# A change to a kernel

A Trainium2 kernel in raw Bass. Each change is traced through the code before it is run; then its result is given, and at the end why.

## The inputs

From the reference program:

~~~python
kernel_name = 'mk_vit_tower_cls_d1_tok_img512_d41d87'
~~~

The reference program's inputs, by name, type and shape:

~~~text
x: float32 [16, 32, 32, 29]
cls_tok: float32 [1, 1, 512]
L0_tok_W: float32 [29, 512]
L0_attn_log_lambda: float32 [128]
L0_attn_B: float32 [128, 512]
L0_attn_C: float32 [512, 128]
L0_attn_log_dt: float32 []
L0_ffn_Wa: float32 [3, 160, 160]
L0_ffn_ba: float32 [3, 160]
L0_ffn_Ws: float32 [3, 160, 160]
L0_ffn_bs: float32 [3, 160]
~~~

## The kernel

This version passes the check below. Parts that the changes do not touch are left out, as marked.

~~~python
import math
from contextlib import ExitStack
import numpy as np
import concourse.bass as bass
from concourse import mybir
F32 = mybir.dt.float32
F32R = mybir.dt.float32r
ALU = mybir.AluOpType
ACT = mybir.ActivationFunctionType
AX = mybir.AxisListType
def position_table(seq_len, d_model):
    position = np.arange(seq_len, dtype=np.float32)[:, None]
    div_term = np.exp(np.arange(0, d_model, 2, dtype=np.float32) * (-math.log(10000.0) / d_model))
    pe = np.zeros((seq_len, d_model), dtype=np.float32)
    pe[:, 0::2] = np.sin(position * div_term)
    pe[:, 1::2] = np.cos(position * div_term)
    return pe
def after(eng, sem, count):
    if isinstance(count, int) and count <= 0:
        return
    eng.wait_ge(sem, count)
SU_CENTRED, SU_BW, SU_CLSVE, SU_CLSN, SU_PARTS, SU_PE, SU_VAR, SU_CLST, SU_CLSU, SU_H, SU_ALL = (
    6, 7, 10, 15, 19, 27, 28, 29, 30, 31, 32)
TS_W, TS_C, TS_R, TS_PE, TS_CLST, TS_CLSU, TS_FFN, TS_CLSH = 1, 2, 3, 3, 12, 13, 14, 15
SA_ROOT, SA_C, SA_EXP, SA_REM, SA_FFN = 3, 4, 14, 15, 17
IDENT, CONSTS = 4, 21
def vit_layer(nc, x, cls_tok, tok_w, log_lambda, B, C, log_dt, Wa, ba, Ws, bs, pe, out):
    P = 128
    BATCH, GRID_H, GRID_W, F = x.shape
    D = tok_w.shape[1]
    NS = B.shape[0]
    TOK = GRID_H * GRID_W
    TPG = 4
    GT = TPG * P
    TILES = TOK // P
    GROUPS = BATCH * TOK // GT
    DC = D // P
    BLK = 32
    NB = P // BLK
    RG = NS + BLK
    GE = Wa.shape[1]
    REM = GE - P
    EPS = 1e-5
    HALF = 0.5
    NIB_A, OPC_ADD, ALU_LO, OP_START = 0, 25, 16, 10
    IN_OP = OP_START + OPC_ADD
    X_OP = 80 + OPC_ADD
    FIELDS, NIB = 4, 16
    YC = X_OP + 2
    RESULT = 100
    OUT_LO, CARRY, RES_END = 128, 160, 192
    LO_ROW = 8
    NFEAT = 9
    KF = 2 * 2 * NFEAT
    MAGIC = 1.5 * 2.0 ** 23
# ... lines 56 to 59 left out
    with ctx:
        def sb(name, shape, dt=F32):
            return ctx.enter_context(nc.sbuf_tensor(name, shape, dt))
        def sem(name):
            return ctx.enter_context(nc.semaphore(name))
        ident = sb("ident", [P, P])
# ... lines 66 to 74 left out
        CT = sb("CT", [P, D])
        w_feat = sb("w_feat", [KF, 8, P], F32R)
        w2_main = sb("w2_main", [P, 2, P])
        w2_main_rem = sb("w2_main_rem", [P, 2, REM])
        w2_rem_main = sb("w2_rem_main", [P, 2, P])
        w2_rem = sb("w2_rem", [P, P])
# ... lines 81 to 98 left out
        BW = sb("BW", [P, DC, RG])
# ... lines 100 to 110 left out
        top1 = sb("top1", [P, 2, GE])
        bot1 = sb("bot1", [REM, 2, GE])
        diag1 = sb("diag1", [P, P])
        spread1 = sb("spread1", [P, 2, P])
        top0 = sb("top0", [P, 2, GE])
        rem0 = sb("rem0", [P, GE])
        bias_main = sb("bias_main", [P, 2, 2])
        bias_rem = sb("bias_rem", [P, 2])
        zf = sb("zf", [P, 8, 2, NFEAT])
        zr = sb("zr", [P, 8, 2, 2, NFEAT], F32R)
# ... lines 121 to 128 left out
        stateT_cls = sb("stateT_cls", [P, P])
# ... lines 130 to 154 left out
        both = sb("both", [P, TPG, 2])
# ... lines 156 to 174 left out
        bank = [ctx.enter_context(nc.psum_tensor(f"bank{n}", [P, 512], F32)) for n in range(8)]
# ... lines 176 to 180 left out
        ld_b, ld_w, ld_c, ld_lam, ld_cls = (sem(n) for n in ("ld_b", "ld_w", "ld_c", "ld_lam", "ld_cls"))
        ld_pe = [sem(f"ld_pe{n}") for n in range(TILES // 2)]
        ld_f1, ld_f0, ld_f3 = sem("ld_f1"), sem("ld_f0"), sem("ld_f3")
        zeroed = sem("zeroed")
        const_step = sem("const_step")
        su_v = sem("su_v")
        su_a = sem("su_a")
        su_tp = sem("su_tp")
        su_t = sem("su_t")
        clip_step = sem("clip_step")
        decay_ready = sem("decay_ready")
        spread_done = sem("spread_done")
        x_loaded = [sem("x_loaded0"), sem("x_loaded1")]
        x_hi = sem("x_hi")
        x_split, xT_ready, xT_copied = sem("x_split"), sem("xT_ready"), sem("xT_copied")
        u_ready, var_read, state_read = sem("u_ready"), sem("var_read"), sem("state_read")
        v1 = [sem(f"v1_{n}") for n in range(8)]
        sd1_ready = sem("sd1_ready")
        state_scaled, scan_ready, carry_ready, stateT_ready = sem("state_scaled"), sem("scan_ready"), sem("carry_ready"), sem("stateT_ready")
        h_ready = [sem(f"h_ready{c}") for c in range(TPG)]
        h_added = [sem(f"h_added{c}") for c in range(TPG)]
        h_stat, h_aggr = sem("h_stat"), sem("h_aggr")
        v2 = [sem(f"v2_{n}") for n in range(5)]
        ve2_ready, sd2_ready, scale_ready = sem("ve2_ready"), sem("sd2_ready"), sem("scale_ready")
        y_done, hits_done, max_done, pos_done, op_hi_done, marks_done, both_done, masks_done, feat_done = (
# ... lines 206 to 216 left out
        def load_x(eng, g, row, par):
            after(eng, x_split, g - 2)
            after(eng, v1[1], g - 2)
            eng.dma_start(x_in[:, par, :, :], xf[bass.ds(row, GT), :].rearrange("(c p) f -> p c f", p=P)
                          ).then_inc(x_loaded[par], 16)
        def store(eng, g, b, half, par):
            after(eng, o_done, g + 1)
            eng.dma_start(out[b, 1 + half * GT:1 + (half + 1) * GT, :].rearrange("(c p) d -> p c d", p=P),
                          o_sb[:, par, :, :]).then_inc(o_stored[par], 16)
        @block.sync
        def _(sp):
# ... lines 228 to 231 left out
            for c in range(0, TILES, 2):
                sp.dma_start(pe_sb[:, c:c + 2, :], pe[c * P:(c + 2) * P, :].rearrange("(c p) d -> p c d", p=P)
                             ).then_inc(ld_pe[c // 2], 16)
            sp.dma_start(cls_sb[:, :], cls_tok[0, :, :].to_broadcast([P, D])).then_inc(ld_cls, 16)
            load_x(sp, 1, 0, 1)
            load_x(sp, 2, GT, 0)
            sp.wait_ge(zeroed, 4)
            for m, (w, bb) in enumerate(pipes):
                sp.dma_start(top1[:, m, :], w[1, 0:P, :]).then_inc(ld_f1, 16)
                sp.dma_start(bot1[:, m, :], w[1, P:GE, :]).then_inc(ld_f1, 16)
                sp.dma_start(top0[:, m, :], w[0, 0:P, :]).then_inc(ld_f0, 16)
                sp.dma_start(bias_main[:, :, m:m + 1], bb[0:2, 0:P].rearrange("l (p o) -> p l o", o=1),
                             allow_slow_non_contiguous=True).then_inc(ld_f0, 16)
            for q in range(2):
                for m, (w, bb) in enumerate(pipes):
# ... lines 247 to 285 left out
        def _(pool):
# ... lines 287 to 289 left out
            g.memset(tri[:, :], 1.0).then_inc(const_step, 1)
            g.memset(diag1[:, :], 0.0).then_inc(zeroed, 1)
            g.memset(w3[:, :, :], 0.0).then_inc(zeroed, 1)
            g.memset(b3[:, :], 0.0).then_inc(zeroed, 1)
            pool.wait_ge(const_step, 2)
            g.affine_select(out=ident[:, :], in_=ident[:, :], compare_op=ALU.not_equal, fill=1.0, base=0,
                            pattern=[[-1, P]], channel_multiplier=1).then_inc(const_step, 1)
# ... lines 297 to 303 left out
            g.memset(x_parts[:, :, :, :, :].bitcast(F32), 0.0).then_inc(const_step, 1)
            g.memset(zf[:, :, :, :], 0.0).then_inc(const_step, 1)
            g.memset(spread1[:, :, :], 0.0).then_inc(const_step, 1)
            g.memset(ones4[:, :], 1.0).then_inc(const_step, 1)
            g.memset(feat_rows[:, :, :].bitcast(F32), 0.0).then_inc(const_step, 1)
            g.memset(pick_hi[:, :], 0.0).then_inc(const_step, 1)
            g.memset(pick_lo[:, :], 0.0).then_inc(const_step, 1)
            for k in range(3):
                pool.wait_ge(const_step, CONSTS - 6 + 2 * k)
                for pick, base in ((pick_hi, REM * k), (pick_lo, REM * k + LO_ROW)):
                    g.affine_select(out=pick[:, :], in_=pick[:, :], compare_op=ALU.not_equal, fill=1.0, base=-base,
                                    pattern=[[-1, 6]], channel_multiplier=1).then_inc(const_step, 1)
            pool.wait_ge(const_step, CONSTS)
            def split_x(n, par):
                after(pool, x_loaded[par], 16 * n["load"])
                after(pool, xT_ready, n["g"] - 2)
                parts, xin = x_parts[:, par, :, :, :], x_in[:, par, :, :]
                g.tensor_tensor(parts[:, :, 0, 0:F], xin, ones4[:, :].unsqueeze(2).to_broadcast([P, TPG, F]), ALU.mult).then_inc(x_hi, 1)
                g.tensor_copy(parts[:, :, 2, 0:F], xin).then_inc(x_hi, 1)
                after(pool, x_hi, 2 * n["g"])
                g.tensor_tensor(parts[:, :, 1, 0:F], xin, parts[:, :, 0, 0:F].bitcast(F32), ALU.subtract)
                g.tensor_tensor(parts[:, :, 3, 0:F], xin, parts[:, :, 0, 0:F].bitcast(F32), ALU.subtract
                                ).then_inc(x_split, 1)
            pool.wait_ge(su_a, 2)
            g.tensor_scalar(ld_col[:, :], ll_col[:, 0:1], ll_col[:, 1:2], -1.0, ALU.mult, ALU.mult).then_inc(clip_step, 1)
            g.tensor_scalar(ld_row[:, :], ll_row[:, :], ll_col[:, 1:2], -1.0, ALU.mult, ALU.mult).then_inc(clip_step, 1)
            pool.wait_ge(clip_step, 2)
            for c in range(TILES):
                g.tensor_scalar(inv_decay[:, c, :], ld_row[:, :], t_col[:, c:c + 1], -30.0, ALU.mult, ALU.max
                                ).then_inc(clip_step, 1)
            g.tensor_scalar(decayT[:, :], t_row[:, :], ld_col[:, 0:1], -30.0, ALU.mult, ALU.max).then_inc(clip_step, 1)
            pool.wait_ge(clip_step, 3 + TILES)
            g.tensor_scalar(inv_decay[:, :, :], inv_decay[:, :, :], 0.0, None, ALU.min).then_inc(clip_step, 1)
            g.tensor_scalar(decayT[:, :], decayT[:, :], 0.0, None, ALU.min).then_inc(clip_step, 1)
            split_x(dict(g=1, load=1), 1)
            split_x(dict(g=2, load=1), 0)
            pool.wait_ge(su_a, SA_EXP)
            g.tensor_scalar(inv_decay[:, :, :], inv_decay[:, :, :], 1e6, None, ALU.min).then_inc(decay_ready, 1)
            split_x(dict(g=3, load=2), 1)
            split_x(dict(g=4, load=2), 0)
            def write_result(s, par, nt):
                n, T = s + 1, slice(0, nt)
                pool.wait_ge(p3[5], n)
                g.tensor_tensor(active2[:, T], active[:, par, T], active[:, par, T], ALU.add).then_inc(p3[7], 1)
                pool.wait_ge(p3[7], n)
                g.tensor_tensor(is_hot2[:, T, :, :].rearrange("p c o k -> p c (o k)"),
                                is_hot[:, T, :, :].rearrange("p c o k -> p c (o k)"),
                                active2[:, T].unsqueeze(2).to_broadcast([P, nt, 2 * NIB]), ALU.mult).then_inc(p3[6], 1)
                pool.wait_ge(p3[6], n)
                pool.wait_ge(o_scaled, n)
                lo, hi = o_sb[:, par, T, OUT_LO:CARRY], o_sb[:, par, T, CARRY]
                g.tensor_tensor(lo, lo, is_hot2[:, T, :, :].rearrange("p c o k -> p c (o k)"), ALU.add)
                g.tensor_tensor(hi, hi, carry_out[:, T], ALU.add).then_inc(o_done, 1)
# ... lines 357 to 367 left out
        def _(act):
            a = nc.scalar
            act.dma_start(ll_col[:, 0:1], log_lambda.unsqueeze(1)).then_inc(ld_lam, 16)
            act.dma_start(ll_row[:, :], log_lambda.unsqueeze(0).to_broadcast([P, NS])).then_inc(ld_lam, 16)
            act.dma_start(ll_col[:, 1:2], log_dt.unsqueeze(0).to_broadcast([P, 1])).then_inc(ld_lam, 16)
            act.dma_start(C_sb[:, :, :], C.rearrange("(c p) n -> p c n", p=P)).then_inc(ld_c, 16)
            act.wait_ge(ld_lam, 48)
            a.activation(ll_col[:, :], ll_col[:, :], ACT.Exp).then_inc(su_a, 1)
            a.activation(ll_row[:, :], ll_row[:, :], ACT.Exp).then_inc(su_a, 1)
            act.wait_ge(su_v, SU_CLSVE)
            a.activation(cls_sd[:, :], cls_ve[:, :], ACT.Sqrt).then_inc(su_a, 1)
            act.wait_ge(su_t, TS_C)
            a.copy(CT[:, :], bank[3][:, :]).then_inc(su_a, 1)
            for c in range(TILES):
                act.wait_ge(su_tp, c + 1)
                if c >= 2:
                    act.wait_ge(su_t, TS_PE + c - 1)
                a.copy(peT[:, c % 2, :], bank[4 + c % 2][:, :]).then_inc(su_a, 1)
            act.wait_ge(clip_step, 5 + TILES)
            a.activation(decayT[:, :], decayT[:, :], ACT.Exp).then_inc(su_a, 1)
            a.activation(inv_decay[:, :, :], inv_decay[:, :, :], ACT.Exp, scale=-1.0).then_inc(su_a, 1)
            def copy_featT(s):
                n = P if isinstance(s, int) and s == 0 else GT
                act.wait_ge(featT_ready, s + 1)
                a.copy(featT[:, 0:n], ps_T[0:KF, 0:n]).then_inc(featT_copied, 1)
            def relu(s, k):
                n = P if isinstance(s, int) and s == 0 else GT
                act.wait_ge(f_ready[k], s + 1)
                dst = hid1[:, k, 0:n] if k < 5 else hid2[:, k - 5, 0:n]
                a.activation(dst, ps_f[k % 2][:, 0:n], ACT.Relu, bias=bias_rem[:, 1:2] if k == 7 else 0.0
                             ).then_inc(f_relu[k], 1)
            def copy_y3T(s):
                n = P if isinstance(s, int) and s == 0 else GT
                act.wait_ge(y3_parts, s + 1)
                after(act, y3_split, s)
                a.activation(y3_hi[:, 0:n], ps_small[0:3 * REM, 0:n], ACT.Identity, bias=b3_lo[:, 0:1],
                             scale=lo_row[:, 0:1]).then_inc(y3_rounded, 1)
            def copy_xT(g, par):
                act.wait_ge(xT_ready, g)
                after(act, h_ready[TPG - 1], g - 2)
                a.copy(xT[:, par, :], ps_T[:, :]).then_inc(xT_copied, 1)
            def sqrt1(g):
                act.wait_ge(v1[3], g)
                a.activation(sd1[:, :], ve1[:, :], ACT.Sqrt).then_inc(sd1_ready, 1)
            def sqrt2(g, nt):
                act.wait_ge(ve2_ready, g + 1)
                a.activation(sd2[:, 0:nt], ve2[:, 0:nt], ACT.Sqrt).then_inc(sd2_ready, 1)
            def scale_out(s, par, tiles, nstore, last):
                act.wait_ge(scale_ready, s + 1)
                after(act, o_stored[par], 16 * nstore)
                for c in tiles:
                    ins = a.activation(o_sb[:, par, c, :], h1[:, par, c, :], ACT.Identity,
                                       bias=out_bias[:, par, c:c + 1], scale=out_scale[:, par, c:c + 1])
                if last:
                    ins.then_inc(o_scaled, 1)
            def step(s, par, nstore, x_part=True, early=True, mid=True):
                cls = isinstance(s, int) and s == 0
                relu(s, 0)
                relu(s, 1)
                relu(s, 2)
                relu(s, 3)
                if early:
                    sqrt1(s + 2)
                relu(s, 4)
                scale_out(s, par, range(1 if cls else 2), nstore, cls)
                if mid:
                    sqrt2(s + 1, TPG)
                relu(s, 5)
                if not cls:
                    scale_out(s, par, range(2, TPG), nstore, True)
                relu(s, 6)
                if x_part:
                    copy_xT(s + 3, 1 - par)
                relu(s, 7)
                if mid:
                    copy_featT(s + 1)
                copy_y3T(s)
            a.activation(sd1[:, 0:1], cls_ve[:, :], ACT.Sqrt)
            copy_xT(1, 1)
            act.wait_ge(su_t, TS_FFN)
            a.copy(w2_rem_main[:, :, :], bank[4][:, 0:2 * P].rearrange("p (m k) -> p m k", m=2)).then_inc(su_a, 1)
            a.copy(w_feat[:, 0:4, :], bank[6][0:KF, :].rearrange("p (m k) -> p m k", m=4)).then_inc(su_a, 1)
            a.copy(w_feat[:, 4:8, :], bank[7][0:KF, :].rearrange("p (m k) -> p m k", m=4)).then_inc(su_a, 1)
            sqrt1(1)
            sqrt2(0, 1)
            copy_xT(2, 0)
            copy_featT(0)
            act.wait_ge(ld_f0, 16 * 12)
            act.wait_ge(l3_step, 4)
            step(0, 0, 0)
            step(1, 1, 0)
            step(2, 0, 1)
            with act.Fori(1, BATCH - 2) as b:
                step(2 * b + 1, 1, b)
                step(2 * b + 2, 0, b + 1)
            step(GROUPS - 3, 1, BATCH - 2)
            step(GROUPS - 2, 0, BATCH - 1, x_part=False)
            step(GROUPS - 1, 1, BATCH - 1, x_part=False, early=False)
            step(GROUPS, 0, BATCH, x_part=False, early=False, mid=False)
        @block.vector
        def _(dve):
            v = nc.vector
            done = [0]
            def su(ins):
                done[0] += 1
                ins.then_inc(su_v, 1)
                dve.wait_ge(su_v, done[0])
            dve.wait_ge(ld_b, 16)
            su(v.reduce_sum(mean_b[:, :], B_sb[:, :], axis=AX.X))
# ... lines 477 to 482 left out
            assert done[0] == SU_CENTRED
            dve.wait_ge(su_t, TS_W)
            v.tensor_copy(BW[:, :, 0:NS], bank[0][:, :].rearrange("p (c k) -> p c k", c=DC))
            v.tensor_copy(BW[:, :, NS:RG], bank[1][:, :].rearrange("p (c k) -> p c k", c=DC)[:, :, 0:BLK])
# ... lines 487 to 492 left out
            assert done[0] == SU_CLSVE
            dve.wait_ge(su_a, SA_ROOT)
            su(v.reciprocal(cls_r[:, 0:1], cls_sd[:, :]))
            su(v.tensor_tensor(cls_r[:, 1:2], cls_r[:, 0:1], cls_r[:, 0:1], ALU.mult))
# ... lines 497 to 502 left out
            v.tensor_tensor(w_x[64:P, :], W4[64:P, :], w_hi[64:P, :].bitcast(F32), ALU.subtract)
            dve.wait_ge(su_t, TS_R)
            su(v.tensor_copy(r_all[:, :], bank[2][:, 0:RG]))
            v.tensor_copy(r_hi[:, :], r_all[:, :])
# ... lines 507 to 509 left out
            for c in range(TILES):
                dve.wait_ge(ld_pe[c // 2], 16)
                v.bn_stats(stat_pe[:, c, :], pe_sb[:, c, :])
                dve.wait_ge(su_t, TS_PE + c + 1)
                v.tensor_copy(pe_state[:, c, :], bank[6 + c % 2][:, 0:NS])
                su(v.tensor_scalar(pe_var[:, c, :], bank[6 + c % 2][:, NS:RG], 2.0, None, ALU.mult))
            assert done[0] == SU_PE
            for c in range(TILES):
                ins = v.bn_aggr(var_pe[:, c, :], stat_pe[:, c, :])
            su(ins)
            assert done[0] == SU_VAR
            dve.wait_ge(su_t, TS_CLST)
            su(v.tensor_copy(clsT[:, :], bank[0][:, :]))
            assert done[0] == SU_CLST
            dve.wait_ge(const_step, CONSTS)
            dve.wait_ge(ld_f1, 16 * 8)
            dve.wait_ge(ld_f0, 16 * 12)
            for q in range(2):
                for m in range(2):
                    k, r = 2 * q + m, slice(REM * (2 * q + m), REM * (2 * q + m + 1))
                    v.tensor_copy(spread1[:, q, REM * k:REM * (k + 1)], top1[:, m, P:GE])
                    v.tensor_copy(zf[:, k, m, q:q + 3:2], top0[:, m, 0:2])
                    v.tensor_copy(zf[:, k, m, 4:8].rearrange("p (o d) -> p o d", d=2),
                                  top0[:, m, IN_OP:IN_OP + 2].unsqueeze(2).to_broadcast([P, 2, 2]))
                    v.tensor_copy(zf[:, k, m, 8:9], bias_main[:, 0, m:m + 1])
                    v.tensor_copy(zf[:, 5 + q, m, 8:9], bias_main[:, 1, m:m + 1])
                    v.tensor_copy(zf[r, 4, m, q:q + 3:2], rem0[r, 0:2])
                    v.tensor_copy(zf[r, 4, m, 4:8].rearrange("p (o d) -> p o d", d=2),
                                  rem0[r, IN_OP:IN_OP + 2].unsqueeze(2).to_broadcast([REM, 2, 2]))
                    v.tensor_copy(zf[r, 4, m, 8:9], bias_rem[r, 0:1])
                    v.tensor_copy(zf[r, 7, m, 8:9], bias_rem[r, 1:2]).then_inc(spread_done, 1)
            dve.wait_ge(spread_done, 4)
            v.tensor_copy(zr[:, :, :, 0, :], zf[:, :, :, :]).then_inc(spread_done, 1)
            dve.wait_ge(spread_done, 5)
            v.tensor_tensor(zr[:, :, :, 1, :], zf[:, :, :, :], zr[:, :, :, 0, :].bitcast(F32),
                            ALU.subtract).then_inc(spread_done, 1)
            dve.wait_ge(su_t, TS_CLSU)
            v.tensor_copy(stateT_cls[:, :], bank[3][:, 0:P])
            su(v.tensor_copy(carry_cls[:, :], bank[3][:, 0:1]))
            assert done[0] == SU_CLSU
            def u_1(g, tile0):
                dve.wait_ge(u_ready, g)
                v.tensor_tensor(q_prod[:, 0:3, :], u3[:, :, NS:NS + F], pe_var[:, tile0:tile0 + 3, 0:F], ALU.add)
                v.tensor_tensor(q_prod[:, 3:4, :], u1[:, :, NS:NS + F], pe_var[:, tile0 + 3:tile0 + 4, 0:F], ALU.add
                                ).then_inc(var_read, 1)
            def u_2(g, par):
                dve.wait_ge(var_read, g)
                v.tensor_tensor(q_prod[:, :, :], q_prod[:, :, :], x_in[:, par, :, :], ALU.mult).then_inc(v1[1], 1)
            def u_3(g):
                dve.wait_ge(v1[1], g)
                v.reduce_sum(q_sum[:, :], q_prod[:, :, :], axis=AX.X).then_inc(v1[0], 1)
            def u_4(g, tile0):
                dve.wait_ge(v1[0], g)
                v.scalar_tensor_tensor(ve1[:, :], q_sum[:, :], 1.0 / D, var_pe[:, tile0:tile0 + TPG, 1], ALU.mult, ALU.add
                                       ).then_inc(v1[2], 1)
            def u_5(g):
                dve.wait_ge(v1[2], g)
                v.tensor_scalar(ve1[:, :], ve1[:, :], 0.0, EPS, ALU.max, ALU.add).then_inc(v1[3], 1)
            def u_state(g, tile0):
                v.tensor_tensor(state_raw[:, 3:4, :], u1[:, :, 0:NS], pe_state[:, tile0 + 3:tile0 + 4, :], ALU.add)
                v.tensor_tensor(state_raw[:, 0:3, :], u3[:, :, 0:NS], pe_state[:, tile0:tile0 + 3, :], ALU.add
                                ).then_inc(state_read, 1)
            def newton(k, sems, n, t, sd, ve, nt):
                if k:
                    dve.wait_ge(sems[k - 1], n)
                if k == 0:
                    ins = v.reciprocal(t[:, 0, 0:nt], sd)
                elif k == 1:
                    ins = v.tensor_tensor(t[:, 1, 0:nt], t[:, 0, 0:nt], t[:, 0, 0:nt], ALU.mult)
                elif k == 2:
                    ins = v.scalar_tensor_tensor(t[:, 2, 0:nt], t[:, 1, 0:nt], -0.5, ve, ALU.mult, ALU.mult)
                else:
                    ins = v.scalar_tensor_tensor(t[:, 3, 0:nt], t[:, 2, 0:nt], 1.5, t[:, 0, 0:nt], ALU.add, ALU.mult)
                ins.then_inc(sems[k], 1)
            def newton1(k, g):
                if k == 0:
                    dve.wait_ge(sd1_ready, g)
                newton(k, v1[4:8], g, rs1, sd1[:, :], ve1[:, :], TPG)
            def newton2(k, g, nt):
                if k == 0:
                    dve.wait_ge(sd2_ready, g + 1)
                newton(k, v2[0:4], g + 1, rs2, sd2[:, 0:nt], ve2[:, 0:nt], nt)
            def u_scale(g, tile0, c):
                if c == 0:
                    dve.wait_ge(v1[7], g)
                    after(dve, scan_ready, g - 1)
                ins = v.scalar_tensor_tensor(state_in[:, c, :], state_raw[:, c, :], rs1[:, 3, c:c + 1],
                                             inv_decay[:, tile0 + c, :], ALU.mult, ALU.mult)
                if c == TPG - 1:
                    ins.then_inc(state_scaled, 1)
            def early_b(g, par, tile0):
                start = carry_cls[:, 0:1] if par else carry[:, 1, TPG - 1:TPG]
                after(dve, h_ready[TPG - 1], g - 2)
                dve.wait_ge(scan_ready, g)
                v.tensor_tensor_scan(carry[:, par, :], ones4[:, :], ps_scan[:, P - 1:GT:P], start, ALU.mult, ALU.add
                                     ).then_inc(carry_ready, 1)
                for c in range(TPG):
                    if c == 1:
                        dve.wait_ge(carry_ready, g)
                    ins = v.scalar_tensor_tensor(stateT[:, par, c * P:(c + 1) * P], ps_scan[:, c * P:(c + 1) * P],
                                                 start if c == 0 else carry[:, par, c - 1:c],
                                                 decayT[:, (tile0 + c) * P:(tile0 + c + 1) * P], ALU.add, ALU.mult)
                ins.then_inc(stateT_ready, 1)
            def h_add(g, par, tile0, c):
                if c == 0:
                    after(dve, o_scaled, g - 1)
                dve.wait_ge(h_ready[c], g)
                v.tensor_tensor(h1[:, par, c, :], ps_h[c % 2][:, :], pe_sb[:, tile0 + c, :], ALU.add
                                ).then_inc(h_added[c], 1)
            def h_bn(g, par, c):
                dve.wait_ge(h_added[c], g)
                ins = v.bn_stats(st2[:, c, :], h1[:, par, c, :])
                if c == TPG - 1:
                    ins.then_inc(h_stat, 1)
            def h_aggregate(g, nt):
                v.memset(feat[:, 0:nt, NFEAT - 1:NFEAT].bitcast(F32), 1.0)
                for c in range(nt):
                    ins = v.bn_aggr(mv2[:, c, :], st2[:, c, :])
                ins.then_inc(v2[4], 1)
            def h_eps(g, nt):
                dve.wait_ge(v2[4], g + 1)
                v.tensor_scalar(ve2[:, 0:nt], mv2[:, 0:nt, 1], EPS, None, ALU.add).then_inc(ve2_ready, 1)
            def h_norm(g, par, nt):
                T = slice(0, nt)
                dve.wait_ge(v2[3], g + 1)
                v.tensor_scalar(out_scale[:, par, T], rs2[:, 3, T], 1.0, None, ALU.add)
                v.scalar_tensor_tensor(out_bias[:, par, T], mv2[:, T, 0], -1.0, rs2[:, 3, T], ALU.mult, ALU.mult
                                       ).then_inc(scale_ready, 1)
            def h_y(g, par, nt):
                for c in range(nt):
                    ins = v.tensor_scalar(y[:, c, :], h1[:, par, c, 0:YC], mv2[:, c, 0:1], rs2[:, 3, c:c + 1],
                                          ALU.subtract, ALU.mult)
                ins.then_inc(y_done, 1)
            def features(g, par, nt):
                n, T = g + 1, slice(0, nt)
                dve.wait_ge(y_done, n)
                fields = y[:, T, ALU_LO:ALU_LO + FIELDS * NIB]
                weights = nib_w[:, :, :].rearrange("p f k -> p (f k)").unsqueeze(1).to_broadcast([P, nt, FIELDS * NIB])
                v.scalar_tensor_tensor(first_hit[:, T, :, :].rearrange("p c f k -> p c (f k)"), fields, HALF, weights,
                                       ALU.is_gt, ALU.mult).then_inc(hits_done, 1)
                v.tensor_scalar(marks[:, T, :], y[:, T, 0:3], HALF, None, ALU.is_gt).then_inc(marks_done, 1)
                v.tensor_copy(feat[:, T, 4:8:2], y[:, T, X_OP:X_OP + 2]).then_inc(op_hi_done, 1)
                dve.wait_ge(hits_done, n)
                v.reduce_max(hit_max[:, T, :], first_hit[:, T, :, :], axis=AX.X).then_inc(max_done, 1)
                dve.wait_ge(marks_done, n)
                v.tensor_tensor(both[:, T, :], marks[:, T, 1:3], marks[:, T, 0:1].to_broadcast([P, nt, 2]), ALU.mult
                                ).then_inc(both_done, 1)
                dve.wait_ge(op_hi_done, n)
                v.tensor_tensor(feat[:, T, 5:8:2], y[:, T, X_OP:X_OP + 2], feat[:, T, 4:8:2].bitcast(F32), ALU.subtract)
                dve.wait_ge(max_done, n)
                v.tensor_scalar(hit_pos[:, T, :], hit_max[:, T, :], -1.0, float(NIB), ALU.mult, ALU.add
                                ).then_inc(pos_done, 1)
                dve.wait_ge(both_done, n)
                v.tensor_copy(masks[:, par, T, 0], both[:, T, 0])
                v.tensor_tensor(masks[:, par, T, 1], both[:, T, 1], both[:, T, 0], ALU.is_gt).then_inc(masks_done, 1)
                dve.wait_ge(pos_done, n)
                v.scalar_tensor_tensor(feat[:, T, 0:4], hit_max[:, T, :], 0.0, hit_pos[:, T, :], ALU.is_gt, ALU.mult
                                       ).then_inc(feat_done, 1)
                dve.wait_ge(masks_done, n)
                after(dve, o_done, g - 1)
                v.tensor_tensor(active[:, par, T], masks[:, par, T, 0], masks[:, par, T, 1], ALU.add)
                dve.wait_ge(feat_done, n)
                after(dve, featT_ready, g)
                for m in range(2):
                    ins = v.tensor_tensor(
                        feat_rows[:, T, m * KF // 2:(m + 1) * KF // 2].rearrange("p c (d f) -> p c d f", d=2),
                        feat[:, T, :].bitcast(F32).unsqueeze(2).to_broadcast([P, nt, 2, NFEAT]),
                        masks[:, par, T, m:m + 1].unsqueeze(3).to_broadcast([P, nt, 2, NFEAT]), ALU.mult)
                ins.then_inc(rows_ready, 1)
            def split_y3(s, n):
                dve.wait_ge(y3_rounded, s + 1)
                v.scalar_tensor_tensor(y3T[:, 0:n], ps_small[0:3 * REM, 0:n], b3[:, 0:1], y3_hi[:, 0:n].bitcast(F32),
                                       ALU.add, ALU.subtract).then_inc(y3_split, 1)
# ... lines 683 to 707 left out
            def step(s, par, early=True, mid=True):
                cls = isinstance(s, int) and s == 0
                nt_before = 1 if isinstance(s, int) and s == 1 else TPG
                mt, et, mp = TPG * par, TPG * (1 - par), 1 - par
                k = lambda n: None if cls else k_step(n, s - 1, 1 - par, nt_before)
                if not cls:
                    split_y3(s - 1, nt_before * P)
                if not mid:
                    for n in range(6):
                        k(n)
                    return
                g = s + 2
                h_add(s + 1, mp, mt, 0)
                h_bn(s + 1, mp, 0)
                h_add(s + 1, mp, mt, 1)
                k(0)
                h_bn(s + 1, mp, 1)
                k(1)
                if early:
                    u_1(g, et)
                k(2)
                if early:
                    u_2(g, par)
                k(3)
                h_add(s + 1, mp, mt, 2)
                k(4)
                if early:
                    u_3(g)
                    u_state(g, et)
                    u_4(g, et)
                k(5)
                if early:
                    u_5(g)
                h_add(s + 1, mp, mt, 3)
                h_bn(s + 1, mp, 2)
                if early:
                    newton1(0, g)
                h_bn(s + 1, mp, 3)
                if early:
                    newton1(1, g)
                dve.wait_ge(h_stat, s + 1)
                h_aggregate(s + 1, TPG)
                if early:
                    newton1(2, g)
                h_eps(s + 1, TPG)
                if early:
                    newton1(3, g)
                for n in range(4):
                    if early:
                        u_scale(g, et, n)
                    newton2(n, s + 1, TPG)
                h_norm(s + 1, mp, TPG)
                h_y(s + 1, mp, TPG)
                features(s + 1, mp, TPG)
                if early:
                    early_b(g, par, et)
# ... lines 764 to 769 left out
            for n in range(4):
                newton1(n, 1)
            dve.wait_ge(decay_ready, 1)
            for c in range(TPG):
                u_scale(1, 0, c)
            dve.wait_ge(su_t, TS_CLSH)
            su(v.tensor_tensor(h1[:, 0, 0, :], bank[4][:, :], cls_sb[:, :], ALU.add))
            assert done[0] == SU_H
            v.bn_stats(st2[:, 0, :], h1[:, 0, 0, :]).then_inc(h_aggr, 1)
            dve.wait_ge(h_aggr, 1)
            h_aggregate(0, 1)
            h_eps(0, 1)
            dve.wait_ge(su_t, TS_FFN)
            v.tensor_copy(w2_main[:, :, :], bank[5][:, 0:2 * P].rearrange("p (m k) -> p m k", m=2))
            v.tensor_copy(w2_main_rem[:, :, :], bank[5][:, 256:256 + 2 * REM].rearrange("p (m k) -> p m k", m=2))
            su(v.tensor_copy(w2_rem[:, :], bank[5][:, 320:320 + P]))
            assert done[0] == SU_ALL
            early_b(1, 1, 0)
            for n in range(4):
                newton2(n, 0, 1)
            h_norm(0, 0, 1)
            h_y(0, 0, 1)
            features(0, 0, 1)
            dve.wait_ge(ld_f3, 16 * 24)
            v.reduce_max(lo_row[:, :], pick_lo[:, :], axis=AX.X).then_inc(l3_step, 1)
            v.tensor_tensor(pick3[:, :], pick_hi[:, :], pick_lo[:, :], ALU.add).then_inc(l3_step, 1)
            v.tensor_copy(w3[:, :, LO_ROW:LO_ROW + 6], w3[:, :, 0:6]).then_inc(l3_step, 1)
            dve.wait_ge(l3_step, 3)
            v.tensor_tensor(b3_lo[:, :], b3[:, :], lo_row[:, :], ALU.mult).then_inc(l3_step, 1)
            step(0, 0)
            step(1, 1)
            step(2, 0)
            with dve.Fori(1, BATCH - 1) as b:
                step(2 * b + 1, 1)
                step(2 * b + 2, 0)
            step(GROUPS - 1, 1, early=False)
# ... lines 806 to 810 left out
        def _(pe_):
# ... lines 812 to 814 left out
            def su(ins):
                count[0] += 1
                ins.then_inc(su_t, 1)
            pe_.wait_ge(const_step, IDENT)
            pe_.wait_ge(su_v, SU_CENTRED)
            for c in range(DC):
                t.transpose(bank[0][:, tile(c)], B_sb[:, tile(c)], ident[:, :])
# ... lines 822 to 829 left out
            assert count[0] == TS_C
            pe_.wait_ge(su_v, SU_BW)
            for c in range(DC):
                ins = t.matmul(bank[2][:, 0:RG], W4T[:, c, :], BW[:, c, :], start=(c == 0), stop=(c == DC - 1))
            su(ins)
            assert count[0] == TS_R
            for k in range(TILES + 1):
                if k < TILES:
                    pe_.wait_ge(ld_pe[k // 2], 16)
                    if k >= 2:
                        pe_.wait_ge(su_a, SA_C + k - 1)
                    for c in range(DC):
                        ins = t.transpose(bank[4 + k % 2][:, tile(c)], pe_sb[:, k, tile(c)], ident[:, :])
# ... lines 843 to 857 left out
            def early_x(g, par):
                pe_.wait_ge(x_split, g)
                after(pe_, featT_copied, g - 2)
                for c in range(TPG):
                    ins = t.transpose(ps_T[:, tile(c)], x_parts[:, par, c, :, :].rearrange("p n k -> p (n k)").bitcast(F32),
                                      ident[:, :])
                ins.then_inc(xT_ready, 1)
            def early_u(g, par):
                pe_.wait_ge(xT_copied, g)
                after(pe_, state_read, g - 1)
                after(pe_, p3[0], g - 2)
                for c in range(TPG):
                    ins = t.matmul(u3[:, c, :] if c < 3 else ps_small[:, 0:RG], xT[:, par, tile(c)], r_x[:, :],
                                   start=True, stop=True)
                ins.then_inc(u_ready, 1)
            def early_s(g):
                pe_.wait_ge(state_scaled, g)
                after(pe_, stateT_ready, g - 1)
                for c in range(TPG):
                    ins = t.matmul(ps_scan[:, tile(c)], state_in[:, c, :], tri[:, :], start=True, stop=True)
                ins.then_inc(scan_ready, 1)
            def mid_h(g, par, c):
                if c == 0:
                    pe_.wait_ge(stateT_ready, g)
                if c >= 2:
                    pe_.wait_ge(h_added[c - 2], g)
                else:
                    after(pe_, h_added[c + 2], g - 1)
                t.matmul(ps_h[c % 2][:, :], xT[:, par, tile(c)], w_x[:, :], start=True, stop=False)
                t.matmul(ps_h[c % 2][:, :], stateT[:, par, tile(c)], CT[:, :], start=False, stop=True
                         ).then_inc(h_ready[c], 1)
            def back_f(s, nt):
                pe_.wait_ge(rows_ready, s + 1)
                after(pe_, xT_copied, min(s + 2, GROUPS) if isinstance(s, int) else s + 2)
                for c in range(nt):
                    ins = t.transpose(ps_T[:, tile(c)], feat_rows[:, c, :].bitcast(F32),
                                      ident[:, :])
                ins.then_inc(featT_ready, 1)
            def bank_free(s, k):
                if k >= 2:
                    pe_.wait_ge(f_relu[k - 2], s + 1)
                else:
                    after(pe_, f_relu[k + 6], s)
            def back_1(s, k, n):
                if k == 0:
                    pe_.wait_ge(featT_copied, s + 1)
                bank_free(s, k)
                t.matmul(ps_f[k % 2][:, 0:n], w_feat[:, k, :], featT[:, 0:n], start=True, stop=True).then_inc(f_ready[k], 1)
            def back_2(s, q, n):
                k = 5 + q
                bank_free(s, k)
                o = ps_f[k % 2][:, 0:n]
                t.matmul(o, w_feat[:, k, :], featT[:, 0:n], start=True, stop=False)
                for m in range(2):
                    t.matmul(o, w2_main[:, m, :], hid1[:, 2 * q + m, 0:n], start=False, stop=False)
                pe_.wait_ge(f_relu[4], s + 1)
                t.matmul(o, w2_rem_main[:, q, :], hid1[:, 4, 0:n], start=False, stop=True).then_inc(f_ready[k], 1)
            def back_2r(s, n):
                bank_free(s, 7)
                o = ps_f[1][:, 0:n]
                t.matmul(o, w2_rem[:, :], hid1[:, 4, 0:n], start=True, stop=False)
                for k in range(4):
                    ins = t.matmul(ps_f[1][REM * k:REM * (k + 1), 0:n], w2_main_rem[:, k % 2, :], hid1[:, k, 0:n],
                                   start=False, stop=True)
                ins.then_inc(f_ready[7], 1)
            def back_3(s, n, early_g):
                pe_.wait_ge(f_relu[7], s + 1)
                after(pe_, state_read, early_g)
                after(pe_, p3[0], s)
                for k in range(3):
                    ins = t.matmul(ps_small[REM * k:REM * (k + 1), 0:n], w3[:, k, :], hid2[:, k, 0:n], start=True, stop=True)
                ins.then_inc(y3_parts, 1)
            def back_4(s, nt):
                pe_.wait_ge(y3_split, s + 1)
                for c in range(nt):
                    ins = t.matmul(ps_y[:, c, :], y3T[:, tile(c)], pick3[:, :], start=True, stop=True)
                ins.then_inc(y3_ready, 1)
            def step(s, par, x_part=True, early=True, mid=True):
                cls = isinstance(s, int) and s == 0
                n = P if cls else GT
                if cls:
                    mid_h(1, 1, 0)
                    mid_h(1, 1, 1)
                    back_f(0, 1)
                    pe_.wait_ge(su_v, SU_ALL)
                    pe_.wait_ge(l3_step, 4)
                back_1(s, 0, n)
                back_1(s, 1, n)
                if not cls:
                    if mid:
                        mid_h(s + 1, 1 - par, 0)
                        mid_h(s + 1, 1 - par, 1)
                    back_4(s - 1, 1 if isinstance(s, int) and s == 1 else TPG)
                if mid:
                    mid_h(s + 1, 1 - par, 2)
                if early:
                    early_u(s + 2, par)
                back_1(s, 2, n)
                back_1(s, 3, n)
                if mid:
                    mid_h(s + 1, 1 - par, 3)
                back_1(s, 4, n)
                back_2(s, 0, n)
                back_2(s, 1, n)
                if x_part:
                    early_x(s + 3, 1 - par)
                back_2r(s, n)
                if early:
                    early_s(s + 2)
                if mid:
                    back_f(s + 1, TPG)
                back_3(s, n, s + 2 if early else GROUPS)
            pe_.wait_ge(su_v, SU_CLST)
            for c in range(DC):
                ins = t.matmul(bank[3][:, 0:P], BW[:, c, 0:NS], clsT[:, tile(c)], start=(c == 0), stop=(c == DC - 1))
            su(ins)
            assert count[0] == TS_CLSU
            early_x(1, 1)
            early_u(1, 1)
            pe_.wait_ge(ld_f1, 16 * 8)
            pe_.wait_ge(spread_done, 6)
            pe_.wait_ge(su_v, SU_PE)
            for m in range(2):
                t.transpose(bank[5][:, tile(m)], top1[:, m, 0:P], ident[:, :])
                t.transpose(bank[5][:, 256 + REM * m:256 + REM * (m + 1)], bot1[:, m, 0:P], ident[0:REM, 0:REM])
                t.transpose(bank[4][:, tile(m)], spread1[:, m, :], ident[:, :])
            t.transpose(bank[5][:, 320:320 + P], diag1[:, :], ident[:, :])
            for k in range(8):
                ins = t.transpose(bank[6 + k // 4][0:KF, tile(k % 4)],
                                  zr[:, k, :, :, :].rearrange("p m d f -> p (m d f)").bitcast(F32), ident[:, :])
            su(ins)
            assert count[0] == TS_FFN
            pe_.wait_ge(su_v, SU_CLSU)
            pe_.wait_ge(su_a, SA_REM)
            su(t.matmul(bank[4][:, :], stateT_cls[:, :], CT[:, :], start=True, stop=True))
            assert count[0] == TS_CLSH
            early_s(1)
            early_x(2, 0)
            step(0, 0)
            step(1, 1)
            step(2, 0)
            with pe_.Fori(1, BATCH - 2) as b:
                step(2 * b + 1, 1)
                step(2 * b + 2, 0)
            step(GROUPS - 3, 1)
            step(GROUPS - 2, 0, x_part=False)
            step(GROUPS - 1, 1, x_part=False, early=False)
            step(GROUPS, 0, x_part=False, early=False, mid=False)
            back_4(GROUPS, TPG)
_INS = ["x", "cls_tok", "L0_tok_W", "L0_attn_log_lambda", "L0_attn_B", "L0_attn_C", "L0_attn_log_dt",
        "L0_ffn_Wa", "L0_ffn_ba", "L0_ffn_Ws", "L0_ffn_bs"]
def kernel(**inputs):
# ... lines 1010 to 1013 left out
    def give(name, a):
        arrays[name] = a
        args.append(nc.dram_tensor(name, a.shape, mybir.dt.from_np(a.dtype), kind="ExternalInput").ap())
# ... lines 1017 to 1022 left out
    out = nc.dram_tensor("out", (batch, height * width + 1, d_model), F32, kind="ExternalOutput").ap()
# ... lines 1024 to 1027 left out
~~~

## The check

Each version is built for the chip and then run in the instruction-level simulator with its race detector on. The run must end, and the outputs must be finite and agree with the reference within bounds. A version can fail by a data race, a semaphore race, a deadlock, NaN or inf, wrong values, a read of memory that it has not written, or a refusal by the build. The simulator fills memory that was never written with NaN and refuses most reads of bytes that still belong to an earlier tile.

## Change 1, to the kernel above

~~~diff
--- before.py
+++ after.py
@@ -21,8 +21,8 @@
     eng.wait_ge(sem, count)
 SU_CENTRED, SU_BW, SU_CLSVE, SU_CLSN, SU_PARTS, SU_PE, SU_VAR, SU_CLST, SU_CLSU, SU_H, SU_ALL = (
     6, 7, 10, 15, 19, 27, 28, 29, 30, 31, 32)
-TS_W, TS_C, TS_R, TS_PE, TS_CLST, TS_CLSU, TS_FFN, TS_CLSH = 1, 2, 3, 3, 12, 13, 14, 15
-SA_ROOT, SA_C, SA_EXP, SA_REM, SA_FFN = 3, 4, 14, 15, 17
+TS_W, TS_C, TS_R, TS_PE, TS_CLST, TS_CLSU, TS_CLSH, TS_FFN = 1, 2, 3, 3, 12, 13, 14, 15
+SA_ROOT, SA_C, SA_EXP, SA_FFN = 3, 4, 14, 17
 IDENT, CONSTS = 4, 21
 def vit_layer(nc, x, cls_tok, tok_w, log_lambda, B, C, log_dt, Wa, ba, Ws, bs, pe, out):
     P = 128
@@ -190,6 +190,7 @@
         clip_step = sem("clip_step")
         decay_ready = sem("decay_ready")
         spread_done = sem("spread_done")
+        part_step = sem("part_step")
         x_loaded = [sem("x_loaded0"), sem("x_loaded1")]
         x_hi = sem("x_hi")
         x_split, xT_ready, xT_copied = sem("x_split"), sem("xT_ready"), sem("xT_copied")
@@ -339,6 +340,17 @@
             split_x(dict(g=2, load=1), 0)
             pool.wait_ge(su_a, SA_EXP)
             g.tensor_scalar(inv_decay[:, :, :], inv_decay[:, :, :], 1e6, None, ALU.min).then_inc(decay_ready, 1)
+            pool.wait_ge(ld_f1, 16 * 8)
+            pool.wait_ge(ld_f0, 16 * 12)
+            for q in range(2):
+                for m in range(2):
+                    k = 2 * q + m
+                    g.tensor_copy(spread1[:, q, REM * k:REM * (k + 1)], top1[:, m, P:GE])
+                    g.tensor_copy(zf[:, k, m, q:q + 3:2], top0[:, m, 0:2])
+                    g.tensor_copy(zf[:, k, m, 4:8].rearrange("p (o d) -> p o d", d=2),
+                                  top0[:, m, IN_OP:IN_OP + 2].unsqueeze(2).to_broadcast([P, 2, 2]))
+                    g.tensor_copy(zf[:, k, m, 8:9], bias_main[:, 0, m:m + 1])
+                    g.tensor_copy(zf[:, 5 + q, m, 8:9], bias_main[:, 1, m:m + 1]).then_inc(spread_done, 1)
             split_x(dict(g=3, load=2), 1)
             split_x(dict(g=4, load=2), 0)
             def write_result(s, par, nt):
@@ -444,13 +456,13 @@
                 copy_y3T(s)
             a.activation(sd1[:, 0:1], cls_ve[:, :], ACT.Sqrt)
             copy_xT(1, 1)
-            act.wait_ge(su_t, TS_FFN)
-            a.copy(w2_rem_main[:, :, :], bank[4][:, 0:2 * P].rearrange("p (m k) -> p m k", m=2)).then_inc(su_a, 1)
-            a.copy(w_feat[:, 0:4, :], bank[6][0:KF, :].rearrange("p (m k) -> p m k", m=4)).then_inc(su_a, 1)
-            a.copy(w_feat[:, 4:8, :], bank[7][0:KF, :].rearrange("p (m k) -> p m k", m=4)).then_inc(su_a, 1)
             sqrt1(1)
             sqrt2(0, 1)
             copy_xT(2, 0)
+            act.wait_ge(su_t, TS_FFN)
+            a.copy(w2_rem_main[:, :, :], bank[2][:, 0:2 * P].rearrange("p (m k) -> p m k", m=2)).then_inc(su_a, 1)
+            a.copy(w_feat[:, 0:4, :], bank[6][0:KF, :].rearrange("p (m k) -> p m k", m=4)).then_inc(su_a, 1)
+            a.copy(w_feat[:, 4:8, :], bank[7][0:KF, :].rearrange("p (m k) -> p m k", m=4)).then_inc(su_a, 1)
             copy_featT(0)
             act.wait_ge(ld_f0, 16 * 12)
             act.wait_ge(l3_step, 4)
@@ -522,27 +534,15 @@
             su(v.tensor_copy(clsT[:, :], bank[0][:, :]))
             assert done[0] == SU_CLST
             dve.wait_ge(const_step, CONSTS)
-            dve.wait_ge(ld_f1, 16 * 8)
             dve.wait_ge(ld_f0, 16 * 12)
             for q in range(2):
                 for m in range(2):
-                    k, r = 2 * q + m, slice(REM * (2 * q + m), REM * (2 * q + m + 1))
-                    v.tensor_copy(spread1[:, q, REM * k:REM * (k + 1)], top1[:, m, P:GE])
-                    v.tensor_copy(zf[:, k, m, q:q + 3:2], top0[:, m, 0:2])
-                    v.tensor_copy(zf[:, k, m, 4:8].rearrange("p (o d) -> p o d", d=2),
-                                  top0[:, m, IN_OP:IN_OP + 2].unsqueeze(2).to_broadcast([P, 2, 2]))
-                    v.tensor_copy(zf[:, k, m, 8:9], bias_main[:, 0, m:m + 1])
-                    v.tensor_copy(zf[:, 5 + q, m, 8:9], bias_main[:, 1, m:m + 1])
+                    r = slice(REM * (2 * q + m), REM * (2 * q + m + 1))
                     v.tensor_copy(zf[r, 4, m, q:q + 3:2], rem0[r, 0:2])
                     v.tensor_copy(zf[r, 4, m, 4:8].rearrange("p (o d) -> p o d", d=2),
                                   rem0[r, IN_OP:IN_OP + 2].unsqueeze(2).to_broadcast([REM, 2, 2]))
                     v.tensor_copy(zf[r, 4, m, 8:9], bias_rem[r, 0:1])
-                    v.tensor_copy(zf[r, 7, m, 8:9], bias_rem[r, 1:2]).then_inc(spread_done, 1)
-            dve.wait_ge(spread_done, 4)
-            v.tensor_copy(zr[:, :, :, 0, :], zf[:, :, :, :]).then_inc(spread_done, 1)
-            dve.wait_ge(spread_done, 5)
-            v.tensor_tensor(zr[:, :, :, 1, :], zf[:, :, :, :], zr[:, :, :, 0, :].bitcast(F32),
-                            ALU.subtract).then_inc(spread_done, 1)
+                    v.tensor_copy(zf[r, 7, m, 8:9], bias_rem[r, 1:2]).then_inc(part_step, 1)
             dve.wait_ge(su_t, TS_CLSU)
             v.tensor_copy(stateT_cls[:, :], bank[3][:, 0:P])
             su(v.tensor_copy(carry_cls[:, :], bank[3][:, 0:1]))
@@ -779,17 +779,23 @@
             dve.wait_ge(h_aggr, 1)
             h_aggregate(0, 1)
             h_eps(0, 1)
-            dve.wait_ge(su_t, TS_FFN)
-            v.tensor_copy(w2_main[:, :, :], bank[5][:, 0:2 * P].rearrange("p (m k) -> p m k", m=2))
-            v.tensor_copy(w2_main_rem[:, :, :], bank[5][:, 256:256 + 2 * REM].rearrange("p (m k) -> p m k", m=2))
-            su(v.tensor_copy(w2_rem[:, :], bank[5][:, 320:320 + P]))
-            assert done[0] == SU_ALL
             early_b(1, 1, 0)
+            dve.wait_ge(spread_done, 4)
+            dve.wait_ge(part_step, 4)
+            v.tensor_copy(zr[:, :, :, 0, :], zf[:, :, :, :]).then_inc(part_step, 1)
+            dve.wait_ge(part_step, 5)
+            v.tensor_tensor(zr[:, :, :, 1, :], zf[:, :, :, :], zr[:, :, :, 0, :].bitcast(F32),
+                            ALU.subtract).then_inc(part_step, 1)
             for n in range(4):
                 newton2(n, 0, 1)
             h_norm(0, 0, 1)
             h_y(0, 0, 1)
             features(0, 0, 1)
+            dve.wait_ge(su_t, TS_FFN)
+            v.tensor_copy(w2_main[:, :, :], bank[1][:, 0:2 * P].rearrange("p (m k) -> p m k", m=2))
+            v.tensor_copy(w2_main_rem[:, :, :], bank[1][:, 256:256 + 2 * REM].rearrange("p (m k) -> p m k", m=2))
+            su(v.tensor_copy(w2_rem[:, :], bank[1][:, 320:320 + P]))
+            assert done[0] == SU_ALL
             dve.wait_ge(ld_f3, 16 * 24)
             v.reduce_max(lo_row[:, :], pick_lo[:, :], axis=AX.X).then_inc(l3_step, 1)
             v.tensor_tensor(pick3[:, :], pick_hi[:, :], pick_lo[:, :], ALU.add).then_inc(l3_step, 1)
@@ -939,6 +945,7 @@
                     mid_h(1, 1, 0)
                     mid_h(1, 1, 1)
                     back_f(0, 1)
+                    pe_.wait_ge(su_a, SA_FFN)
                     pe_.wait_ge(su_v, SU_ALL)
                     pe_.wait_ge(l3_step, 4)
                 back_1(s, 0, n)
@@ -974,25 +981,25 @@
             assert count[0] == TS_CLSU
             early_x(1, 1)
             early_u(1, 1)
+            pe_.wait_ge(su_v, SU_CLSU)
+            su(t.matmul(bank[4][:, :], stateT_cls[:, :], CT[:, :], start=True, stop=True))
+            assert count[0] == TS_CLSH
+            early_s(1)
+            early_x(2, 0)
+            pe_.wait_ge(state_read, 1)
             pe_.wait_ge(ld_f1, 16 * 8)
-            pe_.wait_ge(spread_done, 6)
+            pe_.wait_ge(part_step, 6)
             pe_.wait_ge(su_v, SU_PE)
             for m in range(2):
-                t.transpose(bank[5][:, tile(m)], top1[:, m, 0:P], ident[:, :])
-                t.transpose(bank[5][:, 256 + REM * m:256 + REM * (m + 1)], bot1[:, m, 0:P], ident[0:REM, 0:REM])
-                t.transpose(bank[4][:, tile(m)], spread1[:, m, :], ident[:, :])
-            t.transpose(bank[5][:, 320:320 + P], diag1[:, :], ident[:, :])
+                t.transpose(bank[1][:, tile(m)], top1[:, m, 0:P], ident[:, :])
+                t.transpose(bank[1][:, 256 + REM * m:256 + REM * (m + 1)], bot1[:, m, 0:P], ident[0:REM, 0:REM])
+                t.transpose(bank[2][:, tile(m)], spread1[:, m, :], ident[:, :])
+            t.transpose(bank[1][:, 320:320 + P], diag1[:, :], ident[:, :])
             for k in range(8):
                 ins = t.transpose(bank[6 + k // 4][0:KF, tile(k % 4)],
                                   zr[:, k, :, :, :].rearrange("p m d f -> p (m d f)").bitcast(F32), ident[:, :])
             su(ins)
             assert count[0] == TS_FFN
-            pe_.wait_ge(su_v, SU_CLSU)
-            pe_.wait_ge(su_a, SA_REM)
-            su(t.matmul(bank[4][:, :], stateT_cls[:, :], CT[:, :], start=True, stop=True))
-            assert count[0] == TS_CLSH
-            early_s(1)
-            early_x(2, 0)
             step(0, 0)
             step(1, 1)
             step(2, 0)
~~~

### Trace

1. Diff by hunk.
   - Constants: TS_CLSH becomes 14, TS_FFN becomes 15, and SA_REM goes.
   - New semaphore `part_step`.
   - Pool gains 20 `tensor_copy` writes into spread1 and zf, with `spread_done` as their count.
   - ACT: the three FFN copies move behind `copy_xT(2, 0)`, and the first reads bank 2 instead of bank 4.
   - DVE: the top1/top0/bias_main copies go, the rem0/bias_rem copies stay on `part_step`, and the zr pair moves behind `early_b(1, 1, 0)`.
   - DVE: the w2 copies read bank 1, after `features(0, 0, 1)`.
   - PE step 0 gains a wait for SA_FFN.
   - PE prologue: CLSH, `early_s(1)` and `early_x(2, 0)` go first, then the transposes into banks 1, 2, 6 and 7.

2. Counts. PE reaches 13 at CLSU, 14 after the bank 4 matmul and 15 after the transposes, so both asserts hold. DVE still does CLSU 30, H 31, ALL 32. ACT reaches 14 after the two decay Exps, then 17 after three copies, which equals SA_FFN. The printed uses of SA_REM are all removed.

3. Are the Pool copies legal, and are their inputs present? All operands are fp32 in SBUF. top1 sits under `ld_f1` 128; top0 and bias_main sit under `ld_f0` 192. Pool waits for both. The zero fills of zf and spread1 are Pool's own memsets, and `pool.wait_ge(const_step, CONSTS)` lies between, so the warning about Q7 cores running apart is met.

4. Do Pool and DVE write the same zf bytes? Pool writes index 0 to 3 and, for q = 0, 1, index 5 and 6. DVE writes index 4 and 7 on rows r. These are disjoint. DVE waits for its own zero-fill predecessor through `const_step` CONSTS, and rem0 and bias_rem through `ld_f0` 192. The dropped `ld_f1` wait guarded only top1, which DVE no longer reads.

5. Does `spread_done` 4 cover all 20 Pool copies? Each trip increments on its fifth copy. A core starts its share of the next instruction only after its share of the last, and an instruction completes when all eight cores do, so 4 covers every one. `part_step` gets 4 DVE increments, then 5 after the zr high copy and 6 after the subtract. One engine increments each semaphore, and no threshold can be met by a different increment.

6. PE reads zr, spread1, top1, bot1 and diag1. It waits for `ld_f1` 128 and `part_step` 6. Increment 6 follows DVE's `spread_done` 4 wait, so the Pool writes of spread1 are ordered before the PE read through DVE. diag1's memset precedes its DMAs through `zeroed`, with the DMA lines partly left out and unchanged.

7. CLSH moved ahead. Bank 4 last held pe transposes of even tiles, read by ACT into peT. PE now waits for `su_v` SU_CLSU = 30, which exceeds SU_PE = 27. DVE's tile 7 product at `su_t` 11 came from PE after it consumed peT, hence after ACT's bank 4 reads. stateT_cls is written just before the increment to 30. CT was copied at `su_a` 4, before any peT copy. SA_REM protected the spread transposes in bank 4; these now go to bank 2, so its loss leaves nothing open there.

8. Banks 1 and 2. Lines 176 to 180, which name ps_T, u3, u1, ps_small and the rest, are left out. Printed orders suggest u3 and ps_small are the two banks at stake, since `early_u(1, 1)` is followed by the new `pe_.wait_ge(state_read, 1)`. `state_read` comes from the last u_state read. u_1 precedes u_2 to u_4 on the same DVE queue in the steady order; the first call is left out. BW's old reads of bank 1 and r_all's of bank 2 ended far earlier. The next writer of u3 or ps_small is `early_u(2, 0)` in step 0, behind SA_FFN and SU_ALL. Both readers of the transposes, ACT on bank 2 and DVE on bank 1, are finished by then.

9. Banks 6 and 7: can mid_h or back_1 overwrite them before ACT copies w_feat? ACT's copies used to precede sqrt1(1), and through v1[7] everything later; that order is gone. back_1 now has `pe_.wait_ge(su_a, SA_FFN)`. But `mid_h(1, 1, 0)` and `mid_h(1, 1, 1)` come before it, waiting only for `stateT_ready` 1. If ps_h were banks 6 and 7, this would race. CLSH's h result for the class token goes to bank 4, and the transposes were moved away from 4 and 5, a move needed only if mid_h writes 4 and 5. That fits ps_h = 4, 5 and ps_f = 6, 7, though the alias lines do not show it. Bank 4 itself: `stateT_ready` 1 is after DVE's SU_H read, so mid_h is safe there.

10. ps_scan. `early_s(1)` now precedes the transposes. It waits for `state_scaled` 1, while CLSU's DVE reads of bank 3 are ended by `su_v` 30. early_b reads ps_scan before zr, so even a scan bank of 6 or 7 would be read before `part_step` 6.

11. ps_T: `early_x(2, 0)` follows early_u(1), which waited for `xT_copied` 1. back_f(0) waits for `xT_copied` 2 (min(2, GROUPS)), and ACT gives that before its TS_FFN wait. featT then follows in ACT order.

12. Deadlock? PE: early_u(1), CLSH, early_s(1), early_x(2), then `part_step` 6. DVE before that 6 needs su_t 13, u_ready 1, sd1_ready 1, decay_ready 1, su_t 14, scan_ready 1 and spread_done 4. ACT gives sd1_ready after v1[3] only, no longer after FFN. Pool gives decay_ready after SA_EXP, then spread_done after loads; the old DVE also needed those loads before v1[1] could reach 1, so the SP queue does not hold them behind u_2. PE gives 14 and scan_ready before its own wait. Next, newton2(0) needs sd2_ready 1; ACT gives it after `h_eps(0, 1)`, already issued. features(0) has zero-count `after` waits. Then TS_FFN arrives, SU_ALL and l3_step 4 follow, and ACT and PE enter step 0. No cycle.

13. Later trips. split_x(3) and split_x(4) run after the Pool copies and still wait for x_loaded and xT_ready 1 and 2. early_x(3) in step 0 waits for x_split 3. xT_ready 2 precedes FFN on PE. Steps 1, a middle Fori trip and the last step are unchanged, with counts as before.

14. Moved DVE data. newton2 reads sd2 under sd2_ready; h_norm waits for v2[3] = 1. early_b touches carry, stateT and ps_scan only, not rs2, mv2 or h1. The zr values come from a fully filled zf: indices 0 to 3 and 5, 6 from Pool, 4 and 7 from DVE. The arithmetic and the transposed column layout are unchanged.

15. Weighing. No printed line shows a fault. The riskiest access is the transposes in banks 1 and 2, over the early_u results; `pe_.wait_ge(state_read, 1)` closes it before, and SA_FFN with SU_ALL closes it after. The remaining doubt is the unseen bank alias behind mid_h. The forecast is a pass.

Verdict before the run: it passes the check (chance of passing: 85 in 100).

### Result

The version passed the check.

## Why change 1 passed

A near version failed with a data race:

~~~text
RaceCondition: Serialization hazard (Pool instruction with Q7 core 2 reading SBUF partitions 32-47 then Pool instruction with Q7 core 0 reading SBUF partitions 32-47): the earlier instruction is Pool instruction #66 and engine Pool is only synchronized with Pool instructions through #49 when the current instruction issues; two Q7 cores both reading, or both writing, the same 16 SBUF partitions at the same time can corrupt data and hang the Pool engine (seen on trn2 hardware). Make the Pool engine wait for the earlier instruction's completion before it issues the current one.
Earlier instruction:
[cut]
~~~

From that version to this one (the hunks that bear on the fault; 3 others are left out):

~~~diff
--- before.py
+++ after.py
@@ -344,5 +345,5 @@
             for q in range(2):
                 for m in range(2):
-                    k, r = 2 * q + m, slice(REM * (2 * q + m), REM * (2 * q + m + 1))
+                    k = 2 * q + m
                     g.tensor_copy(spread1[:, q, REM * k:REM * (k + 1)], top1[:, m, P:GE])
                     g.tensor_copy(zf[:, k, m, q:q + 3:2], top0[:, m, 0:2])
@@ -350,15 +351,5 @@
                                   top0[:, m, IN_OP:IN_OP + 2].unsqueeze(2).to_broadcast([P, 2, 2]))
                     g.tensor_copy(zf[:, k, m, 8:9], bias_main[:, 0, m:m + 1])
-                    g.tensor_copy(zf[:, 5 + q, m, 8:9], bias_main[:, 1, m:m + 1])
-                    g.tensor_copy(zf[r, 4, m, q:q + 3:2], rem0[r, 0:2])
-                    g.tensor_copy(zf[r, 4, m, 4:8].rearrange("p (o d) -> p o d", d=2),
-                                  rem0[r, IN_OP:IN_OP + 2].unsqueeze(2).to_broadcast([REM, 2, 2]))
-                    g.tensor_copy(zf[r, 4, m, 8:9], bias_rem[r, 0:1])
-                    g.tensor_copy(zf[r, 7, m, 8:9], bias_rem[r, 1:2]).then_inc(spread_done, 1)
-            pool.wait_ge(spread_done, 4)
-            g.tensor_copy(zr[:, :, :, 0, :], zf[:, :, :, :]).then_inc(spread_done, 1)
-            pool.wait_ge(spread_done, 5)
-            g.tensor_tensor(zr[:, :, :, 1, :], zf[:, :, :, :], zr[:, :, :, 0, :].bitcast(F32),
-                            ALU.subtract).then_inc(spread_done, 1)
+                    g.tensor_copy(zf[:, 5 + q, m, 8:9], bias_main[:, 1, m:m + 1]).then_inc(spread_done, 1)
             split_x(dict(g=3, load=2), 1)
             split_x(dict(g=4, load=2), 0)
@@ -544,4 +535,13 @@
             assert done[0] == SU_CLST
             dve.wait_ge(const_step, CONSTS)
+            dve.wait_ge(ld_f0, 16 * 12)
+            for q in range(2):
+                for m in range(2):
+                    r = slice(REM * (2 * q + m), REM * (2 * q + m + 1))
+                    v.tensor_copy(zf[r, 4, m, q:q + 3:2], rem0[r, 0:2])
+                    v.tensor_copy(zf[r, 4, m, 4:8].rearrange("p (o d) -> p o d", d=2),
+                                  rem0[r, IN_OP:IN_OP + 2].unsqueeze(2).to_broadcast([REM, 2, 2]))
+                    v.tensor_copy(zf[r, 4, m, 8:9], bias_rem[r, 0:1])
+                    v.tensor_copy(zf[r, 7, m, 8:9], bias_rem[r, 1:2]).then_inc(part_step, 1)
             dve.wait_ge(su_t, TS_CLSU)
             v.tensor_copy(stateT_cls[:, :], bank[3][:, 0:P])
~~~

The easiest place to break is the set of copies moved to Pool. Every Pool copy kept here covers all partitions from start 0: `spread1[:, q, ...]`, `zf[:, k, ...]` and `zf[:, 5 + q, m, 8:9]`. So each Q7 core stays on the same 16 partitions from one instruction to the next. The copies on rows `r` remain on DVE, for example `v.tensor_copy(zf[r, 4, m, q:q + 3:2], rem0[r, 0:2])`.

The near version issued those row copies as `g.tensor_copy(...)`. REM is 32 (the layout 256 + 2·REM meets 320), so the second trip has `r` = 32 to 63. Cores are counted from the operand's start, so core 0 then reads partitions 32-47, which core 2 reads in a full-height copy. No wait separated them. The message says exactly this: "Q7 core 2 reading SBUF partitions 32-47 then Pool instruction with Q7 core 0 reading SBUF partitions 32-47", with Pool synchronized only through #49 against #66. The pair is likely a full copy followed by a `rem0[r, ...]` copy; the earlier instruction is cut.

The rule comes from the message. The split then needs `dve.wait_ge(spread_done, 4)` before zr, and it is present.

On a chip. No chip run of this version is shown, and a pass in the simulator leaves that open.

The trace in hindsight. The forecast was right. No step that decides the result is false. Step 14's list for early_b is too short: it also reads `carry_cls`, `ones4` and `decayT`, none of which the moved lines write. Steps 3 to 5 decide the moved copies: inputs loaded, disjoint zf indices, 20 copies under `spread_done` 4. They never ask at which partition each Pool operand starts, which is the risk the near run exposes; step 4 names rows r for DVE without saying why they must not go to Pool with no wait between. Steps 8 and 9 rest on left-out bank aliases and guess ps_h = 4, 5 and ps_f = 6, 7. The result settles that the checker finds no conflict in banks 1, 2, 6 or 7 and no deadlock; it does not itself print the aliases. Step 15 ranks the bank 1 and 2 transposes as riskiest, while the run evidence points to the Pool copies.

To carry over. When copies move from DVE to Pool, list the start partition of every operand of neighbouring Pool instructions; where starts differ and two Q7 cores would touch the same 16 partitions, look for a Pool wait on the earlier instruction's completion.
